# A change to a kernel

A Trainium2 kernel in raw Bass for eight cores. Each change is traced through the code before it is run; then its result is given, and at the end why.

## The inputs

From the reference program:

~~~python
kernel_name = 'mk_conv_preact_d2_conv_nhwc192_r2_f5de6b'
~~~

The reference program's inputs, by name, type and shape, before any split over the cores:

~~~text
x: float32 [16, 32, 32, 96]
L0_conv_Wq: float32 [96, 8, 32]
L0_conv_bq: float32 [8, 32]
L0_conv_Wk: float32 [98, 8, 32]
L0_conv_bk: float32 [8, 32]
L0_conv_Wv: float32 [98, 8, 32]
L0_conv_bv: float32 [8, 32]
L0_conv_Wo: float32 [8, 32, 96]
L0_conv_bo: float32 [96]
L1_conv_A: float32 [96, 96]
L1_conv_Bv: float32 [96]
L1_conv_Cv: float32 [96]
L1_conv_Dv: float32 [96]
L1_conv_res_scale: float32 [1]
~~~

## The kernel

This version passes the check below. Parts that the changes do not touch are left out, as marked.

~~~python
import concourse.bass as bass
from concourse import mybir
from contextlib import ExitStack
def after(eng, semaphore, count):
    if count > 0:
        eng.wait_ge(semaphore, count)
def scan_pieces(chunks, length, groups):
    pieces, place, last = [], {}, length - 1
    def piece(name, powers, to, steps, source, source_step, *needs):
        place[name] = len(pieces)
        pieces.append((powers, to, steps, source, source_step, max([place[n] + 1 for n in needs], default=0)))
    def inside(c):
        return f"inside{next(n for n, (c0, c1) in enumerate(groups) if c0 <= c < c1)}.{last}"
    for j in range(1, length):
        for n, (c0, c1) in enumerate(groups):
            piece(f"inside{n}.{j}", [1], slice(c0, c1), slice(j, j + 1), slice(c0, c1), j - 1, *([f"inside{n}.{j - 1}"] if j > 1 else []))
    for c in range(1, chunks):
        piece(f"end{c}", list(range(1, length + 1)), slice(c, c + 1), slice(0, length), slice(c - 1, c), last,
              inside(0) if c == 1 else f"end{c - 1}", inside(c))
    return pieces
def paired_pieces(chunks, length, groups):
    pieces, place, last = [], {}, length - 1
    ends = slice(last, length)
    def piece(name, power, to, steps, source, source_step, *needs):
        place[name] = len(pieces)
        pieces.append(([power], to, steps, source, source_step, max([place[n] + 1 for n in needs], default=0)))
    def pairs(c0, c1, *needs):
        piece(f"pairs{c0}", length, slice(c0 + 1, c1, 2), ends, slice(c0, c1 - 1, 2), last, *needs)
    def end(c, back, *needs):
        piece(f"end{c}", back * length, slice(c, c + 1), ends, slice(c - back, c - back + 1), last, *needs)
    def rest(c0, c1, power, *needs):
        piece(f"rest{c0}.{power}", power, slice(c0, c1), slice(power - 1, power), slice(c0 - 1, c1 - 1), last, *needs)
    for j in range(1, length):
        for n, (c0, c1) in enumerate(groups):
            piece(f"inside{n}.{j}", 1, slice(c0, c1), slice(j, j + 1), slice(c0, c1), j - 1, *([f"inside{n}.{j - 1}"] if j > 1 else []))
    inside = [f"inside{n}.{last}" for n in range(len(groups))]
    pairs(0, 4, inside[0], inside[1])
    pairs(4, 8, inside[1], inside[2])
    end(3, 2, "pairs0")
    end(2, 1, "pairs0")
    rest(1, 3, 1, "pairs0")
    rest(1, 3, 2, "pairs0")
    end(5, 2, "end3", "pairs4")
    end(4, 1, "end3")
    rest(1, 3, 3, "pairs0")
    rest(3, 5, 1, "end2")
    end(6, 1, "end5")
    end(7, 2, "end5")
    rest(3, 5, 2, "end2")
    rest(3, 5, 3, "end2")
    for power in range(1, length):
        rest(5, 8, power, "end6")
    assert (chunks, groups) == (8, [(0, 2), (2, 5), (5, 8)])
    return pieces
def pieces_through(pieces, chunk):
    return max(n for n, p in enumerate(pieces) if p[1].start <= chunk < p[1].stop) + 1
def conv_attention_scan(nc, ins, out, shape, heads, depth, groups):
    B, H, W, C = shape
    f32 = mybir.dt.float32
    ALU, ACT, AX = mybir.AluOpType, mybir.ActivationFunctionType, mybir.AxisListType
    P = 128
    N_TOK = H * W
    HP, WP = H + 2, W + 2
    BR, BC = 4, 8
    KR, KC = BR + 2, BC + 2
    NB, NQ, NK, KPAD = W // BC, BR * BC, KR * KC, 64
    STRIPS = H // BR
    SLOTS = B * STRIPS
    HG = heads // 2
    QC = NB * NQ
    CA = C + 3
    NSEQ = H + W + 2
    CHUNK = 4
    CHUNKS = H // CHUNK
    HALF = H // 2
    MEMBERS = C // groups
    NJ = N_TOK // P
    K_ROWS = [[(0, 6), (6, 8), (14, 10), (24, 10)], [(0, 10), (10, 12), (22, 12)]]
    VALUE_BUFS = 3
    V_ROWS, V_PAIRS = [(0, 12), (12, 24), (24, HP)], NB // 2
    V_KEYS = KC * max(r1 - r0 for r0, r1 in V_ROWS)
    WIN_SLOTS = [-1, 1, 3, 7, 8, 10]
    V_SLOTS = [0, 0, 1, 2, 4, 5, 7, 8, 9, 10, 11, 12]
    EPS, SCALE = 1e-5, float(depth) ** -0.5
    PADS = 2
# ... lines 86 to 89 left out
    PLACES = ("early", "mid", "late", "end")
    XT_JOBS = [4, 2]
    JOBS = {(-1, n): job for n, job in enumerate([("XT", 0, u) for u in range(XT_JOBS[0])] + [("G1", 0), ("K", 0, 0, 0), ("K", 0, 0, 1)])}
# ... lines 93 to 97 left out
    ORDER = sorted(JOBS, key=lambda at: (at[0], PLACES.index(at[1]) if at[0] >= 0 else at[1]))
    def drained_by_act(job):
        return job[0] == "XT" or (job[0] == "K" and job[3] == 0)
    def done_at(job):
        return [JOBS[at] for at in ORDER].index(job) + 1
    def drains_to(job):
        return sum(drained_by_act(JOBS[at]) == drained_by_act(job) for at in ORDER[:done_at(job)])
    ctx = ExitStack()
    with ctx:
        def sb(name, dims, dt=f32):
            return ctx.enter_context(nc.sbuf_tensor(name, dims, dt))
        def pb(name, banks=1):
            return ctx.enter_context(nc.psum_tensor(name, [P, 512 * banks], f32))
        def sem(name):
            return ctx.enter_context(nc.semaphore(name))
# ... lines 113 to 126 left out
        powers = sb("powers", [C, 8, C])
        made_vecs = sb("made_vecs", [C, 2])
        A1, T1, A2, T2, A3, A4, T4, A8 = range(8)
        POWER = {1: A1, 2: A2, 3: A3, 4: A4, 8: A8}
# ... lines 131 to 142 left out
        DS = depth + 1
# ... lines 144 to 156 left out
        blank = sb("blank", [P, P])
# ... lines 158 to 162 left out
        state = sb("state", [C, 2, CHUNKS, CHUNK, NSEQ])
# ... lines 164 to 172 left out
        pt_ps, op_ps, qt_ps, scan_ps, v_ps, job_ps = (pb(n) for n in ("pt_ps", "op_ps", "qt_ps", "scan_ps", "v_ps", "job_ps"))
        SCAN_BANKS = [[scan_ps], [v_ps, score_banks[0], qt_ps, score_banks[1]]]
        OUT_BANKS = [[job_ps, pt_ps], [op_ps, scan_ps]]
        LAST = SLOTS - 1
        def halves(s):
            return (0, 1) if s == LAST else (None,)
        def count(s, g):
            return s + 1 + (g or 0)
        def heads_of(g):
            return slice(0, heads) if g is None else slice(HG * g, HG * g + HG)
        def pairs_of(g):
            return range(HG) if g is None else range(HG // 2 * g, HG // 2 * (g + 1))
        def scores_of(g):
            banks = score_ps[:, :].rearrange("p (r h k) -> p r h k", r=2, k=KPAD)[:, :, 0:HG, 0:NK]
            return banks if g is None else banks[:, g:g + 1]
        def by_bank(ap, g):
            n = 2 if g is None else 1
            return ap.rearrange("p (r h) k -> p r h k", r=n)
        def pt_bank(g):
            return job_ps if g == 1 else pt_ps
        def o_bank(g):
            return op_ps if g is None else score_banks[g]
        def ot_bank(g):
            return qt_ps[:, 2 * QC:4 * QC] if g is None else pt_bank(g)
        def proj_bank(s):
            return v_ps[0:C, 0:QC] if s in (LAST - 2, LAST) else op_ps[0:C, 3 * QC:4 * QC]
        NORM_ROWS = [[(0, BR + 1), (BR + 1, 3 * BR + 1), (3 * BR + 1, H)], [(0, 2 * BR + 1), (2 * BR + 1, H)]]
        def parts_to(i, row):
            return (len(NORM_ROWS[0]) if i else 0) + next(n + 1 for n, (_, r1) in enumerate(NORM_ROWS[i]) if min(row, H) <= r1)
        BANK_OF = {("XT", 0, 1): score_banks[0], ("XT", 0, 2): score_banks[1], ("XT", 0, 3): qt_ps, ("G1", 0): v_ps, ("K", 0, 0, 1): pt_ps, ("K", 0, 1, 1): scan_ps} | {("K", 1, part, 1): scan_ps for part in range(len(K_ROWS[1]))}
# ... lines 203 to 211 left out
        stats1_done, guarded1, rstd1 = (sem(n) for n in ("stats1_done", "guarded1", "rstd1"))
        stats2_done, averaged2, guarded2, rstd2 = (sem(n) for n in ("stats2_done", "averaged2", "guarded2", "rstd2"))
        members_made = sem("members_made")
        g2_done = sem("g2_done")
# ... lines 216 to 218 left out
        scan_mm = [sem("scan_mm0"), sem("scan_mm1")]
        scan_add = [sem("scan_add0"), sem("scan_add1")]
        gain_ready, line_gain_ready = sem("gain_ready"), sem("line_gain_ready")
        own_ready = [sem("own_ready0"), sem("own_ready1")]
        down_weighed = [sem("down_weighed0"), sem("down_weighed1")]
        down_pool = [sem("down_pool0"), sem("down_pool1")]
        along_weighed, down_dve = sem("along_weighed"), sem("down_dve")
        dr2 = sem("dr2")
        line_terms = [sem("line_terms0"), sem("line_terms1")]
        lines_added = [sem("lines_added0"), sem("lines_added1")]
        last_lines, y_ready = sem("last_lines"), sem("y_ready")
        out_done, out_copied = sem("out_done"), [sem("out_copied0"), sem("out_copied1")]
        tiles_done, tiles_copied = sem("tiles_done"), [sem("tiles_copied0"), sem("tiles_copied1")]
        stored = sem("stored")
        power_done, power_made = sem("power_done"), sem("power_made")
        job_done, act_drained, dve_drained = sem("job_done"), sem("act_drained"), sem("dve_drained")
        parity_made = sem("parity_made")
        x_halves, x_loaded = [sem("x_halves0"), sem("x_halves1")], sem("x_loaded")
        norm_in, mask_in, weights_in, drift_in, scan_in = (sem(n) for n in ("norm_in", "mask_in", "weights_in", "drift_in", "scan_in"))
        pos_in = [sem("pos_in0"), sem("pos_in1")]
        values_zeroed, pads_zeroed, borders_zeroed = (sem(n) for n in ("values_zeroed", "pads_zeroed", "borders_zeroed"))
        blank_zeroed = sem("blank_zeroed")
        DRIFT_IN, WO_IN, SCAN_IN = 32, 32, 32
        lines_in, wo_in, value_weights_in = (sem(n) for n in ("lines_in", "wo_in", "value_weights_in"))
        drift_done, drift_made, lines_made, fixed_made = (sem(n) for n in ("drift_done", "drift_made", "lines_made", "fixed_made"))
        dr_made = sem("dr_made")
        xp_img = [xp[:, i, :].rearrange("p (h w) -> p h w", w=WP) for i in range(2)]
        def key_part(i, part, keys):
            r0, n = K_ROWS[i][part]
            return keys.rearrange("p (r w) -> p r w", w=WP)[:, r0:r0 + n, :]
        def key_bank(i, part, bank):
            n = K_ROWS[i][part][1]
            return bank[:, 0:n * WP].rearrange("p (r w) -> p r w", w=WP)
        def value_parts(s):
            i, n = divmod(s, STRIPS)
            parts = [(len(V_ROWS) * i + g, max(r0, BR * n), min(r1, BR * n + KR)) for g, (r0, r1) in enumerate(V_ROWS)]
            return [p for p in parts if p[1] < p[2]]
        def loads_of(s):
            return 16 * sum(2 * len(value_parts(n)) for n in range(s % VALUE_BUFS, s + 1, VALUE_BUFS))
        def groups_at(slot):
            return [g for g in range(len(WIN_SLOTS)) if WIN_SLOTS[g] == slot]
        def pairs_at(slot):
            return [m for m in range(len(V_SLOTS)) if V_SLOTS[m] == slot]
        def drained(job):
            return act_drained if drained_by_act(job) else dve_drained
        def by_head(scores):
            return scores.rearrange("p (h k) -> p h k", k=KPAD)
        def pair_at(j):
            return 2 * (j % 2) + j // 2
        def columns(i, t0, t1):
            return state[:, i].rearrange("c a j n -> c (a j) n")[:, t0:t1, 0:W]
        def rows(i, t0, t1):
            return state[:, i].rearrange("c a j n -> c (a j) n")[:, t0:t1, W:W + H]
        def diagonal(i, k):
            return state[:, i].rearrange("c a j n -> c (a j) n")[:, :, W + H + k]
        DOWN_CHUNKS = [[(0, 4), (4, 8)], [(0, 2), (2, 4)]]
        LINE_CHUNKS = [(0, 4), (4, 8)]
        TILES = N_TOK // P
        def diagonals(i):
            return state[:, i].rearrange("c a j n -> c n (a j)")[:, W + H:W + H + 2]
        LINES = [slice(0, (W + 1) * (H - 1) + 1, W + 1), slice(W - 1, (W - 1) * H + 1, W - 1)]
        SCAN_GROUPS = [(0, 2), (2, 5), (5, 8)]
        PIECES = [scan_pieces(CHUNKS, CHUNK, [(0, 4), (4, 8)]), paired_pieces(CHUNKS, CHUNK, SCAN_GROUPS)]
        SCAN_FROM = SLOTS - 4
        SCAN_AT = [(SCAN_FROM, 4)] + [(SLOTS - 3, k) for k in range(1, 4)] + [(SLOTS - 2, k) for k in range(4)] + [(LAST, 2)]
        TAIL_PIECES = range(len(SCAN_AT), len(PIECES[0]))
        NORM2_SLOT = STRIPS + 2
        def pieces_at(s, k):
            return [SCAN_AT.index((s, k))] if (s, k) in SCAN_AT else []
        def scan_bank(i, p):
            _, to, steps = PIECES[i][p][:3]
            n, a = steps.stop - steps.start, len(range(to.start, to.stop, to.step or 1))
            return SCAN_BANKS[i][p % len(SCAN_BANKS[i])][0:C, 0:a * n * NSEQ].rearrange("c (a j n) -> c a j n", j=n, n=NSEQ)
        ROUNDS = [[(T1, None, A1)], [(A2, T1, A1), (T2, A1, T1)], [(A3, T1, A2), (A4, T2, A2), (T4, A2, T2)], [(A8, T4, A4)]]
        POWER_SLOT = 3
        block = ctx.enter_context(nc.Block())
        def line_part(k, c0, c1):
            first, step = LINES[k].start, LINES[k].step
            return slice(first + step * CHUNK * c0, first + step * (CHUNK * c1 - 1) + 1, step)
        def tiles_to_store(u):
            n = TILES // 2
            return y_t[1][:, n * u:n * u + n, :], by_token[:, 1, n * C * u:n * C * (u + 1)].rearrange("p (t c) -> p t c", c=C)
        def chunk_rows(c0, c1):
            return slice(W * CHUNK * c0, W * CHUNK * c1)
        def down(i, c0, c1):
            return columns(i, CHUNK * c0, CHUNK * c1)
        def along(i, c0, c1):
            return rows(i, CHUNK * c0, CHUNK * c1).rearrange("c w h -> c h w")
        def by_rows(ap):
            return ap.rearrange("c (h q j) -> c h q j", q=W // NJ, j=NJ)
        def y_half(u):
            n = NJ // 2
            return y_cm[:, :].rearrange("c j (h q) -> c h q j", q=W // NJ)[:, :, :, n * u:n * u + n]
        def half_of(ap, u):
            n = NJ // 2
            return by_rows(ap)[:, :, :, n * u:n * u + n]
        @block.sync
        def _(sp):
            half = slice(NJ // 2 * C, NJ * C)
            sp.dma_start(ident, ins["constants"][:, 0:P]).then_inc(norm_in, 16)
            sp.dma_start(by_token[:, 0, half], x_v[0][:, half]).then_inc(x_halves[1], 16)
            for r in range(2):
                sp.dma_start(wv_rows[:, P * r:P * r + P].rearrange("c (g n) -> c g n", g=2), ins["rows"][:, 0:heads * depth].rearrange("c (g r n) -> c r g n", g=2, r=2)[:, r])\
                    .then_inc(drift_in, 16)
            key_query = slice(0, 2 * heads * depth)
            sp.dma_start(weights[:, 0:2, :].rearrange("c k n -> c (k n)"), ins["weights"][:, key_query]).then_inc(weights_in, 16)
            sp.dma_start(xp[C:CA, 0, :], ins["pos_k"]).then_inc(pos_in[0], 16)
            sp.dma_start(pos, ins["rows"][:, heads * depth:]).then_inc(lines_in, 16)
            sp.dma_start(wv, ins["weights"][:, 2 * heads * depth:]).then_inc(value_weights_in, 16)
            sp.dma_start(fixed_in[:, P:], ins["constants"][:, P:]).then_inc(mask_in, 16)
            sp.dma_start(vecs[:, :], ins["vectors"]).then_inc(scan_in, 16)
            sp.dma_start(powers[:, A1, :], ins["A"]).then_inc(scan_in, 16)
            sp.wait_ge(xp_ready, 1)
            sp.dma_start(by_token[:, 1, :], x_v[1]).then_inc(x_loaded, 16)
            sp.dma_start(xp[C:CA, 1, :], ins["pos_k"]).then_inc(pos_in[1], 16)
            def load_values(s):
                after(sp, pv_done, s - VALUE_BUFS + 1)
                for g, r0, r1 in value_parts(s):
                    sp.wait_ge(v_ready, V_PAIRS * (g + 1))
                    n, first = divmod(s, STRIPS)[1], V_ROWS[g % len(V_ROWS)][0]
                    dst, src = KC * (r0 - BR * n), KC * (r0 - first)
                    for e in range(2):
                        sp.dma_start(v_sb[KPAD * e + dst:KPAD * e + dst + KC * (r1 - r0), s % VALUE_BUFS, :, e].rearrange("k b j d -> k b (j d)"),
                                     v_tok[src:src + KC * (r1 - r0), g % 2, :, e].rearrange("k b j d -> k b (j d)")).then_inc(v_loaded[s % VALUE_BUFS], 16)
            sp.wait_ge(values_zeroed, 1)
            sp.wait_ge(ones_made, 1)
            for s in range(SLOTS):
                load_values(s)
            def store(u):
                sp.wait_ge(out_copied[u], 1)
                half = slice(NJ // 2 * C * u, NJ // 2 * C * (u + 1))
                sp.dma_start(y_v[0][:, half], by_token[:, 0, half]).then_inc(stored, 16)
            store(0)
            sp.wait_ge(tiles_copied[0], 1)
            sp.dma_start(*tiles_to_store(0)).then_inc(stored, 16)
            store(1)
            sp.wait_ge(stored, 16 * 4)
        @block.tensor
        def _(pe):
            def scores(s):
                i, n = divmod(s, STRIPS)
                pe.wait_ge(q_ready, s + 1)
                after(pe, masked, s)
                needed = next(p for p, (r0, rows_) in enumerate(K_ROWS[i]) if BR * n + KR <= r0 + rows_)
                for hg in range(2):
                    pe.wait_ge(drained(("K", i, needed, hg)), drains_to(("K", i, needed, hg)))
                    for r in range(2):
                        part = slice(2 * depth * r, 2 * depth * (r + 1))
                        for b in range(NB):
                            keys = k_bd[part, i, hg].rearrange("p h (r w) -> p h r w", w=WP)
                            keys = keys[:, :, BR * n:BR * n + KR, BC * b:BC * b + KC]
                            dst = score_banks[r][NQ * b:NQ * b + NQ, 2 * KPAD * hg:2 * KPAD * (hg + 1)]
                            dst = by_head(dst)[:, :, 0:NK].rearrange("p h (r w) -> p h r w", w=KC)
                            done = nc.tensor.matmul(dst, q_sb[part, s % 2, hg, NQ * b:NQ * b + NQ], keys, start=True, stop=True)
                done.then_inc(scored, 1)
            def queries(s):
# ... lines 375 to 479 left out
            def power_round(r):
# ... lines 481 to 490 left out
                done.then_inc(power_done, 1)
            def scan_product(i, p):
                nb = len(SCAN_BANKS[i])
                terms, to, steps, source, source_step, needs = PIECES[i][p]
                over_steps = steps.stop - steps.start == len(terms)
                if p == 0:
                    pe.wait_ge(power_made, len(ROUNDS))
                    pe.wait_ge(in_pool[i], 2 - i)
                if i == 0 and p < 2:
                    pe.wait_ge(in_dve[0], p + 1)
                    pe.wait_ge(in_act[0], p + 1)
                if i == 1 and p < 3:
                    pe.wait_ge(in_dve[1], p + 2)
                    pe.wait_ge(in_act[1], p + 1)
                after(pe, scan_add[i], max(needs, p - nb + 1))
                for n, power in enumerate(terms):
                    dst = scan_bank(i, p)[:, :, n, :] if over_steps else scan_bank(i, p)[:, n:n + 1, 0, :]
                    done = nc.tensor.matmul(dst, powers[:, POWER[power], :], state[:, i, source, source_step, :], start=True, stop=True)
                done.then_inc(scan_mm[i], 1)
            def out_transposes(u):
                pe.wait_ge(y_ready, u + 1)
                for j in range(NJ // 2):
                    done = nc.tensor.transpose(OUT_BANKS[0][u][:, C * j:C * j + C], y_cm[:, u * (NJ // 2) + j, :], ident[0:C, 0:C])
                done.then_inc(out_done, 1)
            def tile(t):
                return OUT_BANKS[1][2 * t // TILES][:, C * (t % (TILES // 2)):C * (t % (TILES // 2) + 1)]
            def open_tiles(u):
                nc.tensor.matmul(tile(TILES // 2 * u), blank[:, :], blank[:, 0:C], start=True, stop=False)
            def out_own(u):
                if u == 0:
                    pe.wait_ge(lines_added[1], 2)
                    pe.wait_ge(down_pool[1], len(DOWN_CHUNKS[1]))
                else:
                    pe.wait_ge(last_lines, 2)
                for t in range(TILES // 2 * u, TILES // 2 * (u + 1)):
                    done = nc.tensor.matmul(tile(t), own[:, 1, P * t:P * t + P], ident[0:C, 0:C], start=False, stop=t == TILES // 2 * (u + 1) - 1, is_transpose=True)
                done.then_inc(tiles_done, 1)
            def out_rows(u):
                pe.wait_ge(scan_add[1], len(PIECES[1]))
                for h in range(H // 2 * u, H // 2 * (u + 1)):
                    part = slice(W * (h % CHUNK), W * (h % CHUNK) + W)
                    nc.tensor.matmul(tile(h // CHUNK)[part], rows(1, 0, W)[:, :, h], c_diag[:, :], start=False, stop=False)
            def drift_sources():
                pe.wait_ge(drift_in, DRIFT_IN)
                for g in range(2):
                    done = nc.tensor.transpose(op_ps[:, 2 * g:2 * g + 2], wv_rows[:, P * g:P * g + P], ident[0:2, 0:2])
                done.then_inc(drift_done, 1)
            def drift_product():
                pe.wait_ge(drift_made, 1)
                pe.wait_ge(wo_in, WO_IN)
                for g in range(2):
                    done = nc.tensor.matmul(op_ps[0:2, P:P + C], wv_pos[:, g, :], wo[:, g, :], start=(g == 0), stop=(g == 1))
                done.then_inc(drift_done, 1)
            def drift_lines():
                pe.wait_ge(drift_made, 2)
                pe.wait_ge(lines_in, 16)
                nc.tensor.matmul(op_ps[0:C, 2 * P:2 * P + W + H], drift[:, :], pos[:, :], start=True, stop=True).then_inc(drift_done, 1)
            def keep_busy(n, bank):
                for _ in range(n):
                    nc.tensor.matmul(bank[:, 0:P], blank[:, :], blank[:, :], start=True, stop=True)
# ... lines 551 to 617 left out
            turn(LAST - 1)
            rest = iter(TAIL_PIECES)
            turn(LAST, 0)
            scan_product(0, next(rest))
            turn(LAST, 1)
            project(LAST - 1)
            project(LAST)
            scan_product(0, next(rest))
            pe.wait_ge(stats2_done, 2 * STATS2)
            group_statistics(op_ps, stats2[:, 1]).then_inc(g2_done, 1)
            scan_product(0, next(rest))
            keep_busy(4, job_ps)
            scan_product(0, next(rest))
            keep_busy(1, job_ps)
            pe.wait_ge(dr_made, 1)
            for p in range(len(PIECES[1])):
                scan_product(1, p)
            pe.wait_ge(averaged2, 1)
            open_tiles(0)
            pe.wait_ge(scan_add[0], len(PIECES[0]))
            open_tiles(1)
            out_rows(0)
            out_own(0)
            out_transposes(0)
            out_rows(1)
            out_own(1)
            out_transposes(1)
        @block.scalar
        def _(act):
            def windows(g):
                i, part = divmod(g, len(V_ROWS))
                r0, r1 = V_ROWS[part]
                act.wait_ge(xp_ready, parts_to(i, r1 - 1))
                after(act, v_done, V_PAIRS * (g - 1))
                first = xp_img[i][:, r0:r1, 0:KC]
                src = bass.AP(tensor=first.tensor, offset=first.offset, ap=[first.ap[0], [BC, NB], [WP, r1 - r0], [1, KC]])
                nc.scalar.activation(xw[:, g % 2, :, 0:KC * (r1 - r0)].rearrange("p b (r w) -> p b r w", w=KC), src, ACT.Copy).then_inc(win_ready, 1)
            def exps(s, g=None):
                act.wait_ge(shifted, count(s, g))
                pr = probs[:, s % 2, heads_of(g), 0:NK]
                nc.scalar.activation(pr, pr, ACT.Exp, scale=SCALE).then_inc(exped, 1)
            def q_copy(s):
                after(act, scored, s - 1)
                act.wait_ge(q_done, s + 1)
                nc.scalar.activation(q_sb[:, s % 2].rearrange("p g q -> p (g q)"), qt_ps[:, 0:2 * QC], ACT.Copy).then_inc(q_ready, 1)
            def v_copy(m):
                g, pair = divmod(m, V_PAIRS)
# ... lines 665 to 678 left out
            def ot_copy(s, g=None):
                after(act, projected, s - 1)
                act.wait_ge(turned, count(s, g))
                h0, h1 = (0, 2) if g is None else (g, g + 1)
                nc.scalar.activation(ot_sb[:, s % 2, h0:h1].rearrange("p g q -> p (g q)"), ot_bank(g)[:, QC * h0:QC * h1], ACT.Copy).then_inc(ot_ready, 1)
            def drain_job(job):
                bank = BANK_OF.get(job, job_ps)
                act.wait_ge(job_done, done_at(job))
                if job[0] == "XT":
# ... lines 688 to 690 left out
                    src = bank[0:C, 0:P * n].rearrange("c (j p) -> c p j", p=P)
                    nc.scalar.activation(dst, src, ACT.Copy).then_inc(act_drained, 1)
                else:
                    _, i, part, hg = job
# ... lines 695 to 705 left out
            def scan_inputs(i, t0, t1):
                act.wait_ge(scale2, i + 1)
                tokens = x1[:, i, :].rearrange("c (h w) -> c h w", w=W)
                nc.scalar.activation(rows(i, t0, t1).rearrange("c w h -> c h w"), tokens[:, :, t0:t1], ACT.Identity, bias=b_bv[:, i, :], scale=s_bv[:, i, :])\
                    .then_inc(in_act[i], 1)
            def own_lines():
                act.wait_ge(line_gain_ready, 2)
                act.wait_ge(own_ready[1], 1)
                for line in LINES:
                    nc.scalar.activation(own[:, 1, line], x1[:, 1, line], ACT.Identity, bias=gain[:, 1, 3:4], scale=gain[:, 1, 2:3]).then_inc(own_ready[1], 1)
            def own_part(i):
                act.wait_ge(gain_ready, 2 * (i + 1))
                nc.scalar.activation(own[:, i, :], x1[:, i, :], ACT.Identity, bias=gain[:, i, 1:2], scale=gain[:, i, 0:1]).then_inc(own_ready[i], 1)
            def weigh_down(i, c0, c1):
                act.wait_ge(scan_add[i], pieces_through(PIECES[i], c1 - 1))
                after(act, down_pool[0], i * len(DOWN_CHUNKS[0]))
                dst = weighed[:, 0, chunk_rows(c0, c1)].rearrange("c (h w) -> c h w", w=W)
                nc.scalar.activation(dst, down(i, c0, c1), ACT.Copy, scale=cvec).then_inc(down_weighed[i], 1)
            def weigh_along(c0, c1):
                act.wait_ge(scan_add[0], pieces_through(PIECES[0], c1 - 1))
                dst = weighed[:, 1, :].rearrange("c (h w) -> c w h", w=W)[:, CHUNK * c0:CHUNK * c1, :]
                nc.scalar.activation(dst, rows(0, CHUNK * c0, CHUNK * c1), ACT.Copy, scale=cvec).then_inc(along_weighed, 1)
            def weigh_lines(i, c0, c1):
                act.wait_ge(scan_add[i], pieces_through(PIECES[i], c1 - 1))
                part = slice(CHUNK * c0, CHUNK * c1)
                nc.scalar.activation(weighed_lines[:, i, :, part], diagonals(i)[:, :, part], ACT.Copy, scale=cvec).then_inc(line_terms[i], 1)
            def out_copy(u):
                act.wait_ge(out_done, u + 1)
                n = NJ // 2 * C
                nc.scalar.activation(by_token[:, 0, u * n:u * n + n], OUT_BANKS[0][u][:, 0:n], ACT.Copy).then_inc(out_copied[u], 1)
            def tiles_copy():
                act.wait_ge(tiles_done, 2)
                n = TILES // 2 * C
                nc.scalar.activation(by_token[:, 1, n:2 * n], OUT_BANKS[1][1][:, 0:n], ACT.Copy).then_inc(tiles_copied[1], 1)
                act.wait_ge(tiles_copied[1], 1)
                act.dma_start(*tiles_to_store(1)).then_inc(stored, 16)
            half = slice(0, NJ // 2 * C)
            act.dma_start(by_token[:, 0, half], x_v[0][:, half]).then_inc(x_halves[0], 16)
            act.wait_ge(blank_zeroed, 1)
            nc.scalar.activation(first_exp[:, :], blank[:, 0:1], ACT.Exp)
            for hg in range(2):
                act.dma_start(wo[2 * depth * hg:2 * depth * (hg + 1)], ins["wo"].rearrange("(r n) (g c) -> n g r c", r=2, g=2)[:, hg]).then_inc(wo_in, 16)
# ... lines 748 to 751 left out
            for g in range(2):
                done = nc.scalar.activation(wv_pos[:, g, :], op_ps[:, 2 * g:2 * g + 2], ACT.Copy)
            done.then_inc(drift_made, 1)
            act.wait_ge(pos_in[0], 16)
# ... lines 756 to 792 left out
                ot_copy(LAST, g)
            weigh_down(0, *DOWN_CHUNKS[0][0])
            weigh_along(*DOWN_CHUNKS[0][0])
            for c0, c1 in SCAN_GROUPS:
                scan_inputs(1, CHUNK * c0, CHUNK * c1)
            weigh_down(0, *DOWN_CHUNKS[0][1])
            weigh_lines(0, 0, CHUNKS)
            own_part(1)
            weigh_along(*DOWN_CHUNKS[0][1])
            own_lines()
            weigh_down(1, *DOWN_CHUNKS[1][0])
            weigh_down(1, *DOWN_CHUNKS[1][1])
            weigh_lines(1, *LINE_CHUNKS[0])
            out_copy(0)
            tiles_copy()
        @block.vector
        def _(dve):
            def add_mask(s, g=None):
                after(dve, transposed, s - 1)
                dve.wait_ge(scored, s + 1)
                nc.vector.tensor_tensor(by_bank(probs[:, s % 2, heads_of(g), 0:NK], g), scores_of(g), by_bank(mask[:, heads_of(g)], g), ALU.add)\
                    .then_inc(masked, 1)
            def drift_lines():
                dve.wait_ge(scan_in, SCAN_IN)
                dve.wait_ge(drift_done, 3)
                terms = op_ps[0:C, 2 * P:2 * P + W + H]
                nc.vector.tensor_scalar(lines[:, 0:W], terms[:, 0:W], bovec, None, ALU.add)
                nc.vector.tensor_copy(lines[:, W:W + H], terms[:, W:W + H]).then_inc(lines_made, 1)
            def maxima(s, g=None):
                dve.wait_ge(masked, count(s, g))
                after(dve, shifted, s - 1)
                nc.vector.tensor_reduce(mx[:, s % 2, heads_of(g)], probs[:, s % 2, heads_of(g), 0:NK], AX.X, ALU.max).then_inc(maxed, 1)
            def normalize_heads(s, g=None):
                order = "p (h d) -> p h d"
# ... lines 827 to 832 left out
                nc.vector.tensor_tensor(o_sb[:, s % 2, :].rearrange(order, d=depth)[:, heads_of(g)], o_heads,
                                        rsum[:, s % 2, heads_of(g)].unsqueeze(2).broadcast_to(list(o_heads.shape)), ALU.mult).then_inc(o_ready, 1)
            def add_residual(s):
                i, n = divmod(s, STRIPS)
# ... lines 837 to 844 left out
            def moments2(i, k):
                n = N_TOK // STATS2
                dve.wait_ge(x1_ready, STRIPS * i + (k + 1) * STRIPS // STATS2)
                nc.vector.bn_stats(stats2[:, i, k, :], x1[:, i, n * k:n * k + n]).then_inc(stats2_done, 1)
            def group_moments(gn, bank, parts, averaged, made):
                nc.vector.bn_aggr(gn[:, 0:2], bank[0:C, 0:MEMBERS * parts * 6]).then_inc(averaged[0], 1)
                dve.wait_ge(*averaged)
                nc.vector.tensor_scalar(gn[:, 2:3], gn[:, 1:2], EPS, None, ALU.add).then_inc(made, 1)
            def normalize(i, part):
                r0, r1 = NORM_ROWS[i][part]
                dve.wait_ge(rstd1, i + 1)
                nc.vector.tensor_scalar(xp_img[i][0:C, 1 + r0:1 + r1, 1:W + 1], x_cm[:, W * r0:W * r1].rearrange("c (h w) -> c h w", w=W),
                                        gn1[:, 0:1], gn1[:, 3:4], ALU.subtract, ALU.mult).then_inc(xp_ready, 1)
            def drain_keys(job):
# ... lines 859 to 863 left out
                nc.vector.tensor_tensor(dst, bank[:, 0:WP * n].unsqueeze(1).broadcast_to([P, 2, WP * n]),
                                        parity[:, :].unsqueeze(2).broadcast_to([P, 2, WP * n]), ALU.mult).then_inc(dve_drained, 1)
            def job_slot(s, where):
                job = JOBS.get((s, where), ("none",))
# ... lines 868 to 879 left out
            def scan_inputs(i, t0, t1):
                dve.wait_ge(scale2, i + 1)
                tokens = x1[:, i, :].rearrange("c (h w) -> c h w", w=W)
                nc.vector.tensor_scalar(columns(i, t0, t1), tokens[:, t0:t1], mean2[:, i, :], s_bv[:, i, :], ALU.subtract, ALU.mult)\
                    .then_inc(in_dve[i], 1)
            def scan_sum(i, p):
                dve.wait_ge(scan_mm[i], p + 1)
                _, to, steps = PIECES[i][p][:3]
                dst = state[:, i, to, steps, :]
                nc.vector.tensor_tensor(dst, dst, scan_bank(i, p), ALU.add).then_inc(scan_add[i], 1)
            def add_down(c0, c1):
                dve.wait_ge(scan_add[1], len(PIECES[1]))
                dve.wait_ge(own_ready[1], 3)
                part = own[:, 1, chunk_rows(c0, c1)].rearrange("c (h w) -> c h w", w=W)
                nc.vector.scalar_tensor_tensor(part, down(1, c0, c1), cvec, part, ALU.mult, ALU.add).then_inc(down_dve, 1)
            def add_lines(c0, c1):
                dve.wait_ge(down_dve, 1)
                for k in range(2):
                    part = own[:, 1, line_part(k, c0, c1)]
                    nc.vector.scalar_tensor_tensor(part, diagonal(1, k)[:, CHUNK * c0:CHUNK * c1], cvec, part, ALU.mult, ALU.add).then_inc(last_lines, 1)
            def tiles_copy():
                dve.wait_ge(tiles_done, 1)
                n = TILES // 2 * C
                nc.vector.tensor_copy(by_token[:, 1, 0:n], OUT_BANKS[1][0][:, 0:n]).then_inc(tiles_copied[0], 1)
            def out_copy(u):
                dve.wait_ge(out_done, u + 1)
                n = NJ // 2 * C
                nc.vector.tensor_copy(by_token[:, 0, u * n:u * n + n], OUT_BANKS[0][u][:, 0:n]).then_inc(out_copied[u], 1)
            def line_gains():
                dve.wait_ge(dr2, 2)
                nc.vector.tensor_scalar(gain[:, 1, 2:3], s_dr[:, 1, :], 3.0, 1.0, ALU.mult, ALU.add).then_inc(line_gain_ready, 1)
                nc.vector.scalar_tensor_tensor(gain[:, 1, 3:4], s_dr[:, 1, :], -3.0, mean2[:, 1, :], ALU.mult, ALU.mult).then_inc(line_gain_ready, 1)
            def power_copy(r):
                dve.wait_ge(power_done, r + 1)
                first, n = ROUNDS[r][0][0], len(ROUNDS[r])
                assert [x[0] for x in ROUNDS[r]] == list(range(first, first + n))
                nc.vector.tensor_copy(powers[:, first:first + n, :].rearrange("c k n -> c (k n)"), scan_ps[0:C, 0:C * n]).then_inc(power_made, 1)
            nc.vector.memset(blank[:, :], 0.0).then_inc(blank_zeroed, 1)
            dve.wait_ge(norm_in, 16)
            nc.vector.tensor_reduce(parity[:, :], ident.rearrange("p (a e d) -> p e a d", e=2, d=depth), AX.XY, ALU.add).then_inc(parity_made, 1)
            of_group = ident[0:C, 0:C].rearrange("p (g m) -> p m g", m=MEMBERS).unsqueeze(3)
            nc.vector.tensor_copy(members[:, :, :].rearrange("p m (g k) -> p m g k", k=MEMBERS),
                                  of_group.broadcast_to([C, MEMBERS, groups, MEMBERS])).then_inc(members_made, 1)
            for u in range(XT_JOBS[0]):
                dve.wait_ge(job_done, u + 1)
# ... lines 925 to 933 left out
            dve.wait_ge(drift_done, 2)
            nc.vector.tensor_scalar(drift[:, :], op_ps[0:2, P:P + C], -1.0, None, ALU.mult).then_inc(drift_made, 1)
            normalize(0, 2)
            dve.wait_ge(mask_in, 16)
# ... lines 938 to 999 left out
            moments2(1, 3)
            scan_sum(0, next(rest))
            dve.wait_ge(g2_done, 1)
            group_moments(gn2[:, 1, :], op_ps, STATS2, (averaged2, 1), guarded2)
            scan_sum(0, next(rest))
            scales(1)
            for n, (c0, c1) in enumerate(SCAN_GROUPS):
                scan_inputs(1, CHUNK * c0, CHUNK * c1)
                if n == 0:
                    nc.vector.tensor_scalar(diagonal(1, 1), x1[:, 1, LINES[1]], mean2[:, 1, :], s_bv[:, 1, :], ALU.subtract, ALU.mult)\
                        .then_inc(in_dve[1], 1)
                    scan_sum(0, next(rest))
            for p in range(len(PIECES[1])):
                scan_sum(1, p)
                if p == 1:
                    line_gains()
            add_down(*LINE_CHUNKS[-1])
            add_lines(*LINE_CHUNKS[-1])
            tiles_copy()
            out_copy(1)
        @block.gpsimd
        def _(pool):
            def shift(s, g=None):
                pool.wait_ge(maxed, count(s, g))
                scores = probs[:, s % 2, heads_of(g), 0:NK]
                nc.gpsimd.tensor_tensor(scores, scores, mx[:, s % 2, heads_of(g)].unsqueeze(2).broadcast_to(list(scores.shape)), ALU.subtract)\
                    .then_inc(shifted, 1)
            def inverse_root(gn, made):
                nc.gpsimd.tensor_tensor(gn[:, 3:4], gn[:, 2:3], minus_half[:, :], ALU.pow).then_inc(made, 1)
            def add_down(i, n):
                part = chunk_rows(*DOWN_CHUNKS[i][n])
                pool.wait_ge(own_ready[i], 1 if i == 0 else 3)
                pool.wait_ge(down_weighed[i], n + 1)
                nc.gpsimd.tensor_tensor(own[:, i, part], own[:, i, part], weighed[:, 0, part], ALU.add).then_inc(down_pool[i], 1)
            def scan_inputs(i):
                pool.wait_ge(scale2, i + 1)
                for k, line in enumerate(LINES[:2 - i]):
                    nc.gpsimd.tensor_scalar(diagonal(i, k), x1[:, i, line], mean2[:, i, :], s_bv[:, i, :], ALU.subtract, ALU.mult)\
                        .then_inc(in_pool[i], 1)
            def drift_scale(i):
                pool.wait_ge(rstd2, i + 1)
                pool.wait_ge(dr_made, 1)
                nc.gpsimd.tensor_tensor(s_dr[:, i, :], gn2[:, i, 3:4], drvec, ALU.mult).then_inc(dr2, 1)
            def gains(i):
                pool.wait_ge(dr2, i + 1)
                nc.gpsimd.tensor_scalar(gain[:, i, 0:1], s_dr[:, i, :], 2.0, 1.0, ALU.mult, ALU.add).then_inc(gain_ready, 1)
                nc.gpsimd.tensor_scalar(gain[:, i, 1:2], s_dr[:, i, :], -2.0, mean2[:, i, :], ALU.mult, ALU.mult).then_inc(gain_ready, 1)
            def own_lines():
                pool.wait_ge(dr2, 1)
                for k, line in enumerate(LINES):
                    nc.gpsimd.tensor_scalar(direct[:, k, :], x1[:, 0, line], mean2[:, 0, :], s_dr[:, 0, :], ALU.subtract, ALU.mult).then_inc(line_terms[0], 1)
            def add_lines(i, source, c0, c1):
                for k in range(2):
                    part = own[:, i, line_part(k, c0, c1)]
                    nc.gpsimd.tensor_tensor(part, part, source[:, k, CHUNK * c0:CHUNK * c1], ALU.add).then_inc(lines_added[i], 1)
            def finish(u):
                pool.wait_ge(along_weighed, len(DOWN_CHUNKS[0]))
                pool.wait_ge(lines_added[0], 4)
                nc.gpsimd.tensor_tensor(y_half(u), half_of(weighed[:, 1, :], u), half_of(own[:, 0, :], u), ALU.add).then_inc(y_ready, 1)
            def residual(i):
                if i == 1:
                    pool.wait_ge(act_drained, drains_to(("XT", 1, 1)))
                nc.gpsimd.tensor_tensor(x_res[:, i, :], x_cm[:, :], fixed[:, :], ALU.add).then_inc(res_ready, 1)
# ... lines 1063 to 1074 left out
            nc.gpsimd.tensor_tensor(fixed[:, :].rearrange("c (h w) -> c h w", w=W), of_columns.broadcast_to([C, H, W]),
                                    of_rows.broadcast_to([C, H, W]), ALU.add).then_inc(fixed_made, 1)
            pool.wait_ge(fixed_made, 1)
            for s in range(1, SLOTS):
# ... lines 1079 to 1102 left out
            inverse_root(gn2[:, 1, :], rstd2)
            scan_inputs(1)
            drift_scale(1)
            gains(1)
            add_down(0, 1)
            pool.wait_ge(down_pool[0], len(DOWN_CHUNKS[0]))
            pool.wait_ge(line_terms[0], 3)
            add_lines(0, weighed_lines[:, 0], 0, CHUNKS)
            finish(0)
            add_down(1, 0)
            add_down(1, 1)
            pool.wait_ge(down_pool[1], 2)
            pool.wait_ge(line_terms[1], 1)
            add_lines(1, weighed_lines[:, 1], *LINE_CHUNKS[0])
            finish(1)
CORES, GROUPS = 8, 32
def shape_constants(h, w):
    import numpy as _np
    br, bc, pad = 4, 8, 64
    kr, kc = br + 2, bc + 2
    r, q, a, b = _np.meshgrid(_np.arange(br), _np.arange(bc), _np.arange(kr), _np.arange(kc), indexing="ij")
    near = (a >= r) & (a <= r + 2) & (b >= q) & (b <= q + 2)
    mask = _np.full((br * bc, pad), -1e30)
    mask[:, :kr * kc] = _np.where(near.reshape(br * bc, kr * kc), 0, -1e30)
    rows, cols = _np.meshgrid(_np.arange(-1, h + 1) - (h - 1) / 2, _np.arange(-1, w + 1) - (w - 1) / 2, indexing="ij")
    pos_k = _np.stack([cols, rows, _np.ones_like(rows)])
    pos_q = _np.zeros((2, w + h))
    pos_q[0, :w], pos_q[1, w:] = cols[0, 1:-1], rows[1:-1, 0]
    constants = _np.concatenate([_np.eye(128), _np.tile(mask, (w // bc, 1))], axis=1)
    f = lambda v: _np.ascontiguousarray(v, dtype=_np.float32)
    return {"pos_k": f(pos_k.reshape(3, -1)), "pos_q": f(pos_q), "constants": f(constants)}
def kernel(**inputs):
# ... lines 1135 to 1143 left out
    constants = shape_constants(h, w)
    def rows_of(name, blank):
        weights = given["L0_conv_W" + name].reshape(-1, hd)
        return _np.concatenate([weights, _np.zeros((blank, hd), weights.dtype), given["L0_conv_b" + name].reshape(1, hd)], axis=0)
# ... lines 1148 to 1159 left out
    args = {n.removeprefix("in_"): nc.dram_tensor(n, a.shape, _mybir.dt.from_np(a.dtype), kind="ExternalInput").ap() for n, a in shards[0].items()}
    out = nc.dram_tensor("out_0", (per, h, w, c), _mybir.dt.float32, kind="ExternalOutput").ap()
# ... lines 1162 to 1165 left out
~~~

## The check

Each version is built for the chip and then run in the instruction-level simulator with its race detector on. The run must end, and the outputs must be finite and agree with the reference within bounds. A version can fail by a data race, a semaphore race, a deadlock, NaN or inf, wrong values, a read of memory that it has not written, or a refusal by the build. The simulator fills memory that was never written with NaN and refuses most reads of bytes that still belong to an earlier tile. The race detector takes semaphore waits and drains, with what follows from them, as order. Queue order serves between TensorE's matmuls and transposes, except in the row-tile case below; on another engine it does not order a compute instruction's write after an earlier compute instruction's read, whatever the distance. It also counts as data races, when nothing orders them, two engines on one PSUM bank and 32-partition quadrant, reads included; two matmuls from different row tiles of one tiling mode into one bank and quadrant; and two Pool instructions in which different Q7 cores both read or both write the same 16 partitions, the cores being counted from each operand's start partition. A wait on an engine's compute instruction covers its earlier compute instructions. Most reads of SBUF or PSUM bytes last written under another tensor's name are refused, padding included.

## Change 1, to the kernel above

~~~diff
--- before.py
+++ after.py
@@ -38,22 +38,18 @@
     pairs(4, 8, inside[1], inside[2])
     end(3, 2, "pairs0")
     end(2, 1, "pairs0")
-    rest(1, 3, 1, "pairs0")
-    rest(1, 3, 2, "pairs0")
     end(5, 2, "end3", "pairs4")
     end(4, 1, "end3")
-    rest(1, 3, 3, "pairs0")
-    rest(3, 5, 1, "end2")
     end(6, 1, "end5")
     end(7, 2, "end5")
-    rest(3, 5, 2, "end2")
-    rest(3, 5, 3, "end2")
     for power in range(1, length):
         rest(5, 8, power, "end6")
     assert (chunks, groups) == (8, [(0, 2), (2, 5), (5, 8)])
     return pieces
-def pieces_through(pieces, chunk):
-    return max(n for n, p in enumerate(pieces) if p[1].start <= chunk < p[1].stop) + 1
+def pieces_over(pieces, c0, c1):
+    return max(n for n, p in enumerate(pieces) if p[1].start < c1 and c0 < p[1].stop) + 1
+def piece_of(pieces, to, step):
+    return max(n for n, p in enumerate(pieces) if p[1] == to and p[2].stop == step + 1) + 1
 def conv_attention_scan(nc, ins, out, shape, heads, depth, groups):
     B, H, W, C = shape
     f32 = mybir.dt.float32
@@ -231,6 +227,7 @@
         tiles_done, tiles_copied = sem("tiles_done"), [sem("tiles_copied0"), sem("tiles_copied1")]
         stored = sem("stored")
         power_done, power_made = sem("power_done"), sem("power_made")
+        rests_opened, rests_seeded, rests_done, rests_made = (sem(n) for n in ("rests_opened", "rests_seeded", "rests_done", "rests_made"))
         job_done, act_drained, dve_drained = sem("job_done"), sem("act_drained"), sem("dve_drained")
         parity_made = sem("parity_made")
         x_halves, x_loaded = [sem("x_halves0"), sem("x_halves1")], sem("x_loaded")
@@ -279,10 +276,18 @@
         LINES = [slice(0, (W + 1) * (H - 1) + 1, W + 1), slice(W - 1, (W - 1) * H + 1, W - 1)]
         SCAN_GROUPS = [(0, 2), (2, 5), (5, 8)]
         PIECES = [scan_pieces(CHUNKS, CHUNK, [(0, 4), (4, 8)]), paired_pieces(CHUNKS, CHUNK, SCAN_GROUPS)]
+        RESTS = [(1, 3), (3, 5)]
+        REST_BANKS = [op_ps, scan_ps]
+        REST_NEEDS = [slice(1, 4, 2), slice(2, 3)]
         SCAN_FROM = SLOTS - 4
         SCAN_AT = [(SCAN_FROM, 4)] + [(SLOTS - 3, k) for k in range(1, 4)] + [(SLOTS - 2, k) for k in range(4)] + [(LAST, 2)]
         TAIL_PIECES = range(len(SCAN_AT), len(PIECES[0]))
         NORM2_SLOT = STRIPS + 2
+        def rest_bank(n):
+            c0, c1 = RESTS[n]
+            return REST_BANKS[n][0:C, 0:(c1 - c0) * (CHUNK - 1) * NSEQ].rearrange("c (a j n) -> c a j n", j=CHUNK - 1, n=NSEQ)
+        def rest_state(n):
+            return state[:, 1, slice(*RESTS[n]), 0:CHUNK - 1, :]
         def pieces_at(s, k):
             return [SCAN_AT.index((s, k))] if (s, k) in SCAN_AT else []
         def scan_bank(i, p):
@@ -349,9 +354,9 @@
                 half = slice(NJ // 2 * C * u, NJ // 2 * C * (u + 1))
                 sp.dma_start(y_v[0][:, half], by_token[:, 0, half]).then_inc(stored, 16)
             store(0)
+            store(1)
             sp.wait_ge(tiles_copied[0], 1)
             sp.dma_start(*tiles_to_store(0)).then_inc(stored, 16)
-            store(1)
             sp.wait_ge(stored, 16 * 4)
         @block.tensor
         def _(pe):
@@ -514,7 +519,24 @@
                 done.then_inc(out_done, 1)
             def tile(t):
                 return OUT_BANKS[1][2 * t // TILES][:, C * (t % (TILES // 2)):C * (t % (TILES // 2) + 1)]
+            def open_rests(n):
+                if n == 0:
+                    pe.wait_ge(averaged2, 1)
+                else:
+                    pe.wait_ge(scan_add[0], len(PIECES[0]))
+                c0, c1 = RESTS[n]
+                width = (c1 - c0) * (CHUNK - 1) * NSEQ
+                nc.tensor.matmul(REST_BANKS[n][0:C, 0:width], blank[:, 0:C], blank[:, 0:1].broadcast_to([P, width]), start=True, stop=False).then_inc(rests_opened, 1)
+            def rest_products(n):
+                c0, c1 = RESTS[n]
+                pe.wait_ge(scan_add[1], piece_of(PIECES[1], REST_NEEDS[n], CHUNK - 1))
+                pe.wait_ge(rests_seeded, n + 1)
+                for j in range(CHUNK - 1):
+                    done = nc.tensor.matmul(rest_bank(n)[:, :, j, :], powers[:, POWER[j + 1], :], state[:, 1, c0 - 1:c1 - 1, CHUNK - 1, :],
+                                            start=False, stop=j == CHUNK - 2)
+                done.then_inc(rests_done, 1)
             def open_tiles(u):
+                pe.wait_ge(rests_made, u + 1)
                 nc.tensor.matmul(tile(TILES // 2 * u), blank[:, :], blank[:, 0:C], start=True, stop=False)
             def out_own(u):
                 if u == 0:
@@ -527,6 +549,7 @@
                 done.then_inc(tiles_done, 1)
             def out_rows(u):
                 pe.wait_ge(scan_add[1], len(PIECES[1]))
+                pe.wait_ge(rests_made, len(RESTS))
                 for h in range(H // 2 * u, H // 2 * (u + 1)):
                     part = slice(W * (h % CHUNK), W * (h % CHUNK) + W)
                     nc.tensor.matmul(tile(h // CHUNK)[part], rows(1, 0, W)[:, :, h], c_diag[:, :], start=False, stop=False)
@@ -630,18 +653,28 @@
             scan_product(0, next(rest))
             keep_busy(1, job_ps)
             pe.wait_ge(dr_made, 1)
-            for p in range(len(PIECES[1])):
+            ends = next(p for p, piece in enumerate(PIECES[1]) if len(range(CHUNKS)[piece[1]]) == 2 and piece[1].step)
+            scan_product(1, 0)
+            open_rests(0)
+            open_rests(1)
+            for p in range(1, ends + 4):
                 scan_product(1, p)
-            pe.wait_ge(averaged2, 1)
+            rest_products(0)
+            for p in range(ends + 4, ends + 6):
+                scan_product(1, p)
+            rest_products(1)
+            for p in range(ends + 6, ends + 8):
+                scan_product(1, p)
+            out_transposes(0)
+            for p in range(ends + 8, len(PIECES[1])):
+                scan_product(1, p)
             open_tiles(0)
-            pe.wait_ge(scan_add[0], len(PIECES[0]))
             open_tiles(1)
             out_rows(0)
+            out_rows(1)
+            out_transposes(1)
+            out_own(1)
             out_own(0)
-            out_transposes(0)
-            out_rows(1)
-            out_own(1)
-            out_transposes(1)
         @block.scalar
         def _(act):
             def windows(g):
@@ -717,22 +750,30 @@
                 act.wait_ge(gain_ready, 2 * (i + 1))
                 nc.scalar.activation(own[:, i, :], x1[:, i, :], ACT.Identity, bias=gain[:, i, 1:2], scale=gain[:, i, 0:1]).then_inc(own_ready[i], 1)
             def weigh_down(i, c0, c1):
-                act.wait_ge(scan_add[i], pieces_through(PIECES[i], c1 - 1))
+                act.wait_ge(scan_add[i], pieces_over(PIECES[i], c0, c1))
                 after(act, down_pool[0], i * len(DOWN_CHUNKS[0]))
                 dst = weighed[:, 0, chunk_rows(c0, c1)].rearrange("c (h w) -> c h w", w=W)
                 nc.scalar.activation(dst, down(i, c0, c1), ACT.Copy, scale=cvec).then_inc(down_weighed[i], 1)
             def weigh_along(c0, c1):
-                act.wait_ge(scan_add[0], pieces_through(PIECES[0], c1 - 1))
+                act.wait_ge(scan_add[0], pieces_over(PIECES[0], c0, c1))
                 dst = weighed[:, 1, :].rearrange("c (h w) -> c w h", w=W)[:, CHUNK * c0:CHUNK * c1, :]
                 nc.scalar.activation(dst, rows(0, CHUNK * c0, CHUNK * c1), ACT.Copy, scale=cvec).then_inc(along_weighed, 1)
             def weigh_lines(i, c0, c1):
-                act.wait_ge(scan_add[i], pieces_through(PIECES[i], c1 - 1))
+                act.wait_ge(scan_add[i], pieces_over(PIECES[i], c0, c1))
                 part = slice(CHUNK * c0, CHUNK * c1)
                 nc.scalar.activation(weighed_lines[:, i, :, part], diagonals(i)[:, :, part], ACT.Copy, scale=cvec).then_inc(line_terms[i], 1)
             def out_copy(u):
                 act.wait_ge(out_done, u + 1)
                 n = NJ // 2 * C
                 nc.scalar.activation(by_token[:, 0, u * n:u * n + n], OUT_BANKS[0][u][:, 0:n], ACT.Copy).then_inc(out_copied[u], 1)
+            def seed_rests(n):
+                c0, c1 = RESTS[n]
+                act.wait_ge(rests_opened, n + 1)
+                act.wait_ge(scan_add[1], max(piece_of(PIECES[1], slice(*group), j) for group in SCAN_GROUPS if group[0] < c1 and c0 < group[1] for j in range(1, CHUNK - 1)))
+                nc.scalar.activation(rest_bank(n), rest_state(n), ACT.Copy).then_inc(rests_seeded, 1)
+            def rest_copy(n):
+                act.wait_ge(rests_done, n + 1)
+                nc.scalar.activation(rest_state(n), rest_bank(n), ACT.Copy).then_inc(rests_made, 1)
             def tiles_copy():
                 act.wait_ge(tiles_done, 2)
                 n = TILES // 2 * C
@@ -799,7 +840,12 @@
             weigh_lines(0, 0, CHUNKS)
             own_part(1)
             weigh_along(*DOWN_CHUNKS[0][1])
+            for n in range(len(RESTS)):
+                seed_rests(n)
             own_lines()
+            for n in range(len(RESTS)):
+                rest_copy(n)
+            act.wait_ge(rests_made, len(RESTS))
             weigh_down(1, *DOWN_CHUNKS[1][0])
             weigh_down(1, *DOWN_CHUNKS[1][1])
             weigh_lines(1, *LINE_CHUNKS[0])
@@ -889,6 +935,7 @@
                 nc.vector.tensor_tensor(dst, dst, scan_bank(i, p), ALU.add).then_inc(scan_add[i], 1)
             def add_down(c0, c1):
                 dve.wait_ge(scan_add[1], len(PIECES[1]))
+                dve.wait_ge(rests_made, len(RESTS))
                 dve.wait_ge(own_ready[1], 3)
                 part = own[:, 1, chunk_rows(c0, c1)].rearrange("c (h w) -> c h w", w=W)
                 nc.vector.scalar_tensor_tensor(part, down(1, c0, c1), cvec, part, ALU.mult, ALU.add).then_inc(down_dve, 1)
@@ -1015,8 +1062,8 @@
                     line_gains()
             add_down(*LINE_CHUNKS[-1])
             add_lines(*LINE_CHUNKS[-1])
+            out_copy(1)
             tiles_copy()
-            out_copy(1)
         @block.gpsimd
         def _(pool):
             def shift(s, g=None):
@@ -1109,12 +1156,12 @@
             pool.wait_ge(line_terms[0], 3)
             add_lines(0, weighed_lines[:, 0], 0, CHUNKS)
             finish(0)
+            finish(1)
             add_down(1, 0)
             add_down(1, 1)
             pool.wait_ge(down_pool[1], 2)
             pool.wait_ge(line_terms[1], 1)
             add_lines(1, weighed_lines[:, 1], *LINE_CHUNKS[0])
-            finish(1)
 CORES, GROUPS = 8, 32
 def shape_constants(h, w):
     import numpy as _np
~~~

### Trace

1. The diff, in order.
- `paired_pieces` loses five `rest` pieces for chunks 1:3 and all three for 3:5, except that the 5:8 rests stay (six removed in all).
- `pieces_through` becomes `pieces_over`; `piece_of` is new.
- Four new semaphores: `rests_opened`, `rests_seeded`, `rests_done`, `rests_made`.
- `RESTS`, `REST_BANKS = [op_ps, scan_ps]`, `REST_NEEDS`, `rest_bank`, `rest_state`.
- SP: `store(1)` moves ahead of the `tiles_copied[0]` wait.
- PE: `open_rests`, `rest_products`; `open_tiles` and `out_rows` wait on `rests_made`; the tail is reordered, with `out_rows(1)`, `out_transposes(1)`, `out_own(1)`, `out_own(0)` at the end.
- Act: `pieces_over` waits, `seed_rests`, `rest_copy`, a self wait.
- DVE: `add_down` waits on `rests_made`; `out_copy(1)` now comes before `tiles_copy()`.
- Pool: `finish(1)` moves ahead of image 1's `add_down`.

Correction to the first line: the removed rests are three for 1:3 and three for 3:5.

2. Sizes. CHUNKS is 8 by the assertion, so H = 32; the diagonal tilings give W = 32, NSEQ = 66, NJ = 8, TILES = 8. C is a multiple of 32 with C + 3 ≤ 128 and heads fitting, so C ≤ 96. A rest region is 2·3·66 = 396 fp32, 1584 bytes, within one 2 KiB bank. The moving operand `blank[:, 0:1].broadcast_to([P, width])` is an SBUF read with step 0, N = 396 ≤ 512. Legal.

3. Numbering of `PIECES[1]`. inside j=1: 0,1,2; j=2: 3,4,5; j=3: 6,7,8; pairs0 9, pairs4 10, end3 11, end2 12, end5 13, end4 14, end6 15, end7 16, rests of 5:8 17,18,19. `ends` asks for two chunks and a truthy step: `slice(0, 2)` has step None, so the first hit is 9. PE runs 1..12, rest 0, 13..14, rest 1, 15..16, `out_transposes(0)`, 17..19. All 20 pieces appear once, and DVE sums 0..19 in the same order. `rest(5, 8, …)` needs end6, which covers end4 and end5. Complete.

4. Do the rest products read finished ends? `piece_of(…, slice(1, 4, 2), 3)` finds pairs0: wait 10, giving chunks 0 and 1. `slice(2, 3)` finds end2: wait 13, which also covers end3. Sources 0:2 and 2:4 at step 3 match what the removed pieces used, with `POWER[j + 1]` for step j. Closed by those two counts.

5. Does the seeded accumulation hold? `open_rests` has `start=True` over 96 partitions and 396 columns: the bits are cleared, then set, with zeros written. Act writes the seed. As the Trainium skill's PSUM page puts it, ScalarE writes neither set nor clear the bits, and a matmul without the first flag adds where the bit is set. The three products with `start=False` use disjoint columns and so add to the seed. The result is the old sum.

6. Seeds read steps 0..2 of chunks 1..4. The wait is the maximum over j = 1, 2 of the overlapping groups: inside1.2 is piece 4, so 5. Step 3 is not read. Step 0 of the state comes from Act, DVE and Pool; products 0..2 waited for `in_act[1]` up to 3, `in_dve[1]` up to 4 and `in_pool[1]` 1, so scan_add 5 carries all of it. Ordered.

7. Are the two banks free at opening? `op_ps`: the last reader shown is `bn_aggr`, covered by `averaged2` 1. `scan_ps`: `scan_add[0]` 13. DVE issues that last sum after its first input group and the diagonal, which is before image 1's sums, and of DVE's inputs product (1,0) needs only those; no cycle. Image 1's products use `v_ps`, the score banks and `qt_ps`. For the rests, Act touches the banks only between `rests_opened`/`rests_seeded` and `rests_done`/`rests_made`. Then `open_tiles(u)` waits `rests_made` u + 1. Clear.

8. Does `rest_copy` collide in `state`? It writes steps 0..2. Inside products read these earlier on PE, and inside sums ended before scan_add 10 and 13. Later ends write step 3. Readers `weigh_down(1)`, `add_down`, `out_rows` each wait for `rests_made` 2. `pieces_over` gives 10 for (0,2), 13 for (2,4), 13 for image 1's (0,4). Correct.

9. Can the early `out_transposes(0)` hang? It needs `y_ready` 1, from Pool's `finish(0)`, which needs `along_weighed` 2 and `lines_added[0]` 4; Act issues those weighings ahead of `seed_rests`. `finish(1)` needs nothing from image 1's add_down. `store(1)` needs DVE `out_copy(1)`, which needs `out_done` 2, issued before both `out_own`. No cycle.

10. The end of the tail. `out_own(u)` ends with `done.then_inc(tiles_done, 1)` whichever u it is. Previously u = 0 came first, so count 1 meant bank `OUT_BANKS[1][0]`, `op_ps`. Now PE issues `out_own(1)` and then `out_own(0)`. tiles_done 1 means `scan_ps` tiles 4..7 are complete; only 2 means `op_ps` is. Does the reader follow the swap? DVE's `tiles_copy` is untouched: `dve.wait_ge(tiles_done, 1)` followed by `tensor_copy(by_token[:, 1, 0:n], OUT_BANKS[1][0][:, 0:n])`, reading `op_ps`.

11. Could another wait order that copy after `out_own(0)`? DVE's preceding waits are `down_dve`, then `out_done` 2, and `out_transposes(1)` precedes both own groups on PE. `out_own(0)` waits for `lines_added[1]` 2 and `down_pool[1]` 2 from Pool, neither of which DVE waits for. Thus PE's four transposes into `tile(0)`..`tile(3)` and DVE's read of the same bank, all quadrants, are unordered. DVE may also copy tiles that still lack the own part. Act's copy waits for 2 and reads `scan_ps`, which is safe.

12. Weighing. The rest machinery closes through steps 3 to 8, and no deadlock shows. The swapped `tiles_done` count leaves a PE write and a DVE read on `op_ps` with no order on every schedule; wrong values would be its consequence in some timings, but the race should be reported first. Since both increments come from one engine in program order, it is not a semaphore race. The forecast is a data race on `op_ps`.

Verdict before the run: it fails with a data race (chance of passing: 3 in 100).

### Result

The version failed with a data race.

~~~text
PsumBankConflict: PSUM bank conflict (core 0): DVE READ(op_ps) and the earlier PE WRITE(op_ps) both use PSUM bank 3, partitions 0-31, and nothing orders them: the earlier instruction is PE instruction #884 and engine DVE is only synchronized with PE instructions through #880.
Prior Instruction I-1457 :  PE Matmult out=[dt.float32@op_ps_set+288:[[512, 128], [1, 96]]] in=[dt.float32@fixed_in_set:[[192, 96], [1, 96]], dt.float32@own_set+1408:[[2048, 96], [1, 128]]] start_tensor_calc=False stop_tensor_calc=True is_transpose=True tile_size=(128, 128) tile_position=(0, 0)  update:S[tiles_done]++1
Current Instruction I-2216 : DVE TensorCopy wait:S[tiles_done]>=1 out=[dt.float32@by_token_set+768:[[1536, 128], [1, 384]]] in=[dt.float32@op_ps_set:[[512, 128], [1, 384]]]  update:S[tiles_copied0]++1
~~~

## Trying a fix

Steps 10 and 11 found it: PE #884 is the last transpose of `out_own(0)`, into `op_ps+288`, and I-2216's `tiles_done` count of 1 reaches only #880, the end of `out_own(1)`. The copies' counts must swap as the producers did; restoring PE's order would undo the change.

~~~diff
--- before.py
+++ after.py
@@ -776,5 +776,5 @@
                 nc.scalar.activation(rest_state(n), rest_bank(n), ACT.Copy).then_inc(rests_made, 1)
             def tiles_copy():
-                act.wait_ge(tiles_done, 2)
+                act.wait_ge(tiles_done, 1)
                 n = TILES // 2 * C
                 nc.scalar.activation(by_token[:, 1, n:2 * n], OUT_BANKS[1][1][:, 0:n], ACT.Copy).then_inc(tiles_copied[1], 1)
@@ -946,5 +946,5 @@
                     nc.vector.scalar_tensor_tensor(part, diagonal(1, k)[:, CHUNK * c0:CHUNK * c1], cvec, part, ALU.mult, ALU.add).then_inc(last_lines, 1)
             def tiles_copy():
-                dve.wait_ge(tiles_done, 1)
+                dve.wait_ge(tiles_done, 2)
                 n = TILES // 2 * C
                 nc.vector.tensor_copy(by_token[:, 1, 0:n], OUT_BANKS[1][0][:, 0:n]).then_inc(tiles_copied[0], 1)
~~~

Count 2 orders DVE's read of `op_ps` after #884. Count 1 covers every write to `scan_ps`, so Act's copy stays ordered, and `out_own(0)` uses another bank. `out_own(0)` waits for Pool's `down_pool[1]` and `lines_added[1]`, which rest on Act work ahead of its `tiles_copy` and on no DVE copy, so no cycle arises. The remaining risk is a fault in the rests that the first report hid; the recount of their waits found none. Chance of passing: 92 in 100.

The patched version passed the check.

The run bears out that the race is closed; by the code DVE's wait for 2 alone closes it, and Act's hunk only drops a wait that Act no longer needs. The patched version was not run on a chip. It cures the fault, adds no surplus order and keeps the change whole. "The copies' counts must swap as the producers did" says too much: only DVE's count had to change, since a count of 2 on Act would be safe too. Neither hunk was tested alone. "restoring PE's order would undo the change" says too much: swapping the two `out_own` calls back would mend it as well, undoing that part alone.

## Why change 1 failed

The rule comes from the check and from the PSUM page of the Trainium skill: two engines on one PSUM bank and quadrant must be ordered, reads included. In the first kernel `out_own(0)` was issued first, so DVE's count covered its bank.

On a chip a meeting of the two can raise `PSUM_COLLISION` and return wrong data, and the copy may take tiles that lack their own term.

The trace in hindsight. The forecast was right, and by the true cause. Step 10 decided it by asking which bank count 1 now stands for; step 11 ruled out any other wait that would order the copy. Step 1 first said "loses five `rest` pieces for chunks 1:3"; the diff removes three for 1:3 and three for 3:5, six in all, as its own correction says. Step 9 rested partly on left-out lines: the printed `add_lines` call for image 0 gives `lines_added[0]` only 2 of the 4 that `finish` needs. Step 7 likewise went by the last reader of `op_ps` that is shown. The pass of the patched version, which keeps the rest seeding, the early transposes and the store order, settles those doubts for the simulator only.

To carry over. When two producer groups on one queue are swapped and share a counting semaphore, recheck for each consumer which groups its count now covers, and whether they include every write to the memory that it reads.
